# A change to a kernel

A Trainium2 kernel in Tile. Each change is traced through the code before it is run; then its result is given, and at the end why.

## The inputs

The reference program's inputs, by name, type and shape:

~~~text
L0_attn_x: float32 [4, 512, 128]
L0_attn_w_qkv: float32 [384, 128]
L0_attn_b_qkv: float32 [384]
L0_attn_w_out: float32 [128, 128]
L0_attn_b_out: float32 [128]
L0_ffn_Wg: float32 [128, 8]
L0_ffn_W1: float32 [8, 128, 256]
L0_ffn_b1: float32 [8, 256]
L0_ffn_W2: float32 [8, 256, 128]
L0_ffn_b2: float32 [8, 128]
L0_c: float32 [4, 128]
L0_wmod: float32 [128, 768]
L1_attn_Wq: float32 [128, 128]
L1_attn_Wk: float32 [128, 128]
L1_attn_Wv: float32 [128, 128]
L1_attn_Wo: float32 [128, 128]
L1_attn_bo: float32 [128]
L1_attn_betas: float32 [1, 4, 1, 1]
L1_attn_mem: float32 [4, 32, 32]
L1_attn_z: float32 [4, 32, 1]
L1_ffn_Wqkv: float32 [6, 128, 3072]
L1_ffn_q_scale: float32 [6, 64]
L1_ffn_k_scale: float32 [6, 64]
L1_ffn_Wo: float32 [6, 1024, 128]
L1_ffn_ln_g: float32 [6, 128]
L1_ffn_ln_b: float32 [6, 128]
L1_ffn_W1: float32 [6, 128, 682]
L1_ffn_b1: float32 [6, 682]
L1_ffn_W2: float32 [6, 341, 128]
L1_ffn_b2: float32 [6, 128]
L1_c: float32 [4, 128]
L1_wmod: float32 [128, 768]
~~~

## The kernel

This version passes the check below.

~~~python
from contextlib import ExitStack
import numpy as np
import concourse.bass as bass
import concourse.tile as tile
from concourse import mybir
from concourse._compat import with_exitstack
F32 = mybir.dt.float32
BF16 = mybir.dt.bfloat16
AF = mybir.ActivationFunctionType
ALU = mybir.AluOpType
AX = mybir.AxisListType
PSUM = bass.MemoryType.PSUM
B, S, D = 4, 512, 128
P = 128
NT = B * S
TB = S // P
H0, HD0 = 16, 8
KA = HD0 + 2
E, FH = 8, 256
H1, HD1 = 4, 32
DEPTH, HW, HDW, WIN = 6, 16, 64, 32
INNER = HW * HDW
NHP = HW // 2
DI = int(D * 4 * 2 / 3)
FCH = [(c * P, min(P, DI - c * P)) for c in range((DI + P - 1) // P)]
HALF = HDW // 2
GQ = 2 * WIN
GK = 3 * WIN
EPS = 1e-5
NEG = -1e30
@with_exitstack
def adaln_kernel(ctx: ExitStack, tc: tile.TileContext, a: dict):
    nc = tc.nc
    mm = nc.tensor.matmul
    tr = nc.tensor.transpose
    act = nc.scalar.activation
    vec, pool_e = nc.vector, nc.gpsimd
    const = ctx.enter_context(tc.tile_pool(name="const", bufs=1))
    state = ctx.enter_context(tc.tile_pool(name="state", bufs=1))
    ln = ctx.enter_context(tc.tile_pool(name="ln", bufs=2))
    def load(src, shape, name, pool=const, q=None, **kw):
        t = pool.tile(list(shape), F32, name=name, **kw)
        (q or nc.sync).dma_start(t, src)
        return t
    xT = [load(a["xT"][:, b * S : (b + 1) * S], [P, S], f"xT{b}", state) for b in range(B)]
    zT = [state.tile([P, S], F32, name=f"zT{b}") for b in range(B)]
    ident = load(a["ident"], [P, P], "ident")
    ident_b = const.tile([P, P], BF16, name="ident_b")
    vec.tensor_copy(ident_b, ident)
    cmask_b = const.tile([P, P], BF16, name="cmask_b")
    wmask_b = const.tile([P, 2, 4, GK], BF16, name="wmask_b")
    with tc.tile_pool(name="masks", bufs=1) as mp:
        vec.tensor_copy(cmask_b, load(a["cmask"], [P, P], "cmask_f", mp))
        pool_e.tensor_copy(wmask_b, load(a["wmask"], [P, 2, 4, GK], "wmask_f", mp))
    mean_w = const.tile([P, P], F32, name="mean_w")
    pool_e.memset(mean_w, 1.0 / D)
    ones_w = const.tile([P, P], F32, name="ones_w")
    pool_e.memset(ones_w, 1.0)
    mhalf = const.tile([P, 2 * HW], F32, name="mhalf")
    pool_e.memset(mhalf, -0.5)
    wl = ctx.enter_context(tc.tile_pool(name="wl", bufs=2))
    early = ctx.enter_context(ExitStack())
    w0 = early.enter_context(tc.tile_pool(name="w0", bufs=1))
    wa = early.enter_context(tc.tile_pool(name="wa", bufs=1))
    conds = [
        (load(a[f"c{n}T"], [P, B], f"cT{n}", wa), load(a[f"wmod{n}"], [P, 6 * D], f"wmod{n}", wa))
        for n in range(2)
    ]
    wqk = load(a["wqk0"], [P, 2, 4, P], "wqk0", w0)
    bqk = load(a["bqk0"], [P, 2, 4], "bqk0", w0)
    pos = load(a["pos0"], [P, 2, S], "pos0", w0, nc.scalar)
    wv = load(a["wv0"], [P, D], "wv0", w0)
    bv = w0.tile([P, D], F32, name="bv0")
    nc.sync.dma_start(bv, a["bv0"].broadcast_to([P, D]))
    wo0 = load(a["wo0"], [P, D], "wo0", w0)
    bo0 = load(a["bo0"], [P, 1], "bo0", w0)
    wg = load(a["wg"], [P, E], "wg", wa)
    ew1 = load(a["ew1"], [P, E, FH], "ew1", wa)
    ew2 = load(a["ew2"], [P, E, 2, D], "ew2", wa, nc.scalar)
    eb1 = load(a["eb1"], [P, E, 2], "eb1", wa)
    eb2 = load(a["eb2"], [E, D], "eb2", wa)
    sel = load(a["sel"], [E, E, P], "sel", wa)
    low = wa.tile([P, E, E], F32, name="low")
    nc.sync.dma_start(low, a["low"].broadcast_to([P, E, E]))
    wqkv1 = load(a["wqkv1"], [P, 3, D], "wqkv1", wa)
    wo1 = load(a["wo1"], [P, D], "wo1", wa)
    bo1 = load(a["bo1"], [P, 1], "bo1", wa)
    gb = wa.tile([P, H1], F32, name="gb1")
    nc.sync.dma_start(gb, a["betas"].broadcast_to([P, H1]))
    mz = wa.tile([P, D + H1], F32, name="mz")
    pool_e.memset(mz, 0.0)
    for h in range(H1):
        r = slice(h * HD1, (h + 1) * HD1)
        nc.sync.dma_start(mz[r, h * HD1 : (h + 1) * HD1], a["mem"][h])
        nc.sync.dma_start(mz[r, D + h : D + h + 1], a["z"][h])
    def load_layer(l):
        wqkv = load(a["Wqkv"][l], [P, 3 * INNER], "wqkv2", wl)
        wo = load(a["Wo"][l].rearrange("(h p) d -> p h d", p=P), [P, NHP, D], "wo2", wl)
        w1 = load(a["W1"][l], [P, 2 * DI], "w12", wl)
        w2 = wl.tile([P, len(FCH), D], F32, name="w22")
        for c, (r0, m) in enumerate(FCH):
            nc.sync.dma_start(w2[0:m, c, :], a["W2"][l, r0 : r0 + m, :])
        prm = load(a["prm"][l], [P, 9], "prm", wl)
        scl = wl.tile([P, 2, 2, HDW], F32, name="scl")
        for w, nm in enumerate(("q_scale", "k_scale")):
            row = a[nm][l : l + 1, :]
            nc.scalar.dma_start(scl[:, w, 0, :], row.broadcast_to([P, HDW]))
            nc.scalar.dma_start(scl[:, w, 1, 0:HALF], row[:, HALF:].broadcast_to([P, HALF]))
            nc.scalar.dma_start(scl[:, w, 1, HALF:], row[:, 0:HALF].broadcast_to([P, HALF]))
        return wqkv, wo, w1, w2, prm, scl
    layers = {0: load_layer(0)}
    rope = load(a["rope"], [P, 4, TB, HDW], "rope", const)
    def layernorm(src, ps, scale, bias, out):
        pm = ps.tile([P, S], F32, name="ln_ps", tag="small")
        mm(pm, mean_w, src, start=True, stop=True)
        xc = ln.tile([P, S], F32, name="ln_xc")
        vec.tensor_tensor(xc, src, pm, ALU.subtract)
        sq = ln.tile([P, S], F32, name="ln_sq")
        act(sq, xc, AF.Square)
        pv = ps.tile([P, S], F32, name="ln_ps", tag="small")
        for t in range(TB):
            mm(pv[:, t : t + 1], sq[:, t * P : (t + 1) * P], mean_w[:, 0:1], start=True, stop=True)
        rs = ln.tile([P, TB], F32, name="ln_rs")
        vec.tensor_scalar(rs, pv[:, 0:TB], EPS, None, ALU.add)
        rp = ln.tile([P, TB], F32, name="ln_rp")
        pool_e.tensor_tensor(rp, rs, mhalf[:, 0:TB], ALU.pow)
        dg = ln.tile([P, TB, P], F32, name="ln_dg")
        vec.tensor_tensor(
            dg,
            ident.unsqueeze(1).broadcast_to([P, TB, P]),
            rp.unsqueeze(2).broadcast_to([P, TB, P]),
            ALU.mult,
        )
        pb = ps.tile([P, S], F32, name="ln_ps", tag="small")
        mm(pb, ones_w, dg.rearrange("p t q -> p (t q)"), start=True, stop=True)
        xn = ln.tile([P, S], F32, name="ln_xn")
        vec.tensor_tensor(xn, xc, pb, ALU.mult)
        pool_e.tensor_scalar(out, xn, scale, bias, ALU.mult, ALU.add)
    def modulation(layer, ps):
        cT, wm = conds[layer]
        e = const.tile([P, B], F32, name=f"mod_e{layer}")
        act(e, cT, AF.Exp, scale=-1.0)
        vec.tensor_scalar(e, e, 1.0, None, ALU.add)
        vec.reciprocal(e, e)
        sl = const.tile([P, B], F32, name=f"mod_s{layer}")
        vec.tensor_tensor(sl, cT, e, ALU.mult)
        pm = ps.tile([P, S], F32, name="mod_ps", tag="small")
        for i in range(6):
            mm(pm[:, i * B : (i + 1) * B], wm[:, i * D : (i + 1) * D], sl, start=True, stop=True)
        mod = const.tile([P, 6, B], F32, name=f"mod{layer}")
        vec.tensor_copy(mod.rearrange("p s b -> p (s b)"), pm[:, 0 : 6 * B])
        for i in (1, 4):
            vec.tensor_scalar(mod[:, i, :], mod[:, i, :], 1.0, None, ALU.add)
        for i in (2, 5):
            g = mod[:, i, :]
            sg = const.tile([P, B], F32, name=f"mod_sg{layer}{i}")
            vec.tensor_scalar(sg, g, 0.0, 2.0, ALU.is_ge, ALU.mult)
            vec.tensor_scalar(sg, sg, -1.0, None, ALU.add)
            ab = const.tile([P, B], F32, name=f"mod_ab{layer}{i}")
            vec.scalar_tensor_tensor(ab, g, -1.0, g, ALU.mult, ALU.max)
            vec.tensor_scalar(ab, ab, 0.25, None, ALU.max)
            vec.tensor_tensor(g, sg, ab, ALU.mult)
        return mod
    def col(mod, i, b):
        return mod[:, i, b : b + 1]
    def pipeline(units, stages):
        last = max(lag for _, lag in stages)
        for i in range(len(units) + last):
            for f, lag in stages:
                if 0 <= i - lag < len(units):
                    f(units[i - lag])
    class Causal:
        def __init__(self, pools, qb, q, k, v, o, rs):
            self.ps_s, self.ps_t, self.work = pools
            self.qb, self.kl = qb, (qb + 1) * P
            self.q, self.k, self.v, self.o, self.rs = q, k, v, o, rs
        def scores(self):
            qb, kl = self.qb, self.kl
            s = self.ps_s.tile([P, S], F32, name="ca_s")
            mm(s[:, :kl], self.q, self.k[:, :kl], start=True, stop=False)
            mm(s[:, qb * P : kl], ident_b, cmask_b, start=False, stop=True)
            nm = self.work.tile([P, 1], F32, name="ca_nm", bufs=4)
            vec.reduce_max(nm, s[:, :kl], axis=AX.X, negate=True)
            self.p = self.work.tile([P, S], F32, name="ca_p", bufs=4)
            act(self.p[:, :kl], s[:, :kl], AF.Exp, bias=nm, accum_out=self.rs)
        def turn(self):
            kl = self.kl
            t = self.ps_t.tile([P, S], F32, name="ca_t")
            for kb in range(self.qb + 1):
                tr(t[:, kb * P : (kb + 1) * P], self.p[:, kb * P : (kb + 1) * P], ident)
            self.pt = self.work.tile([P, S], F32, name="ca_pt", bufs=3)
            vec.tensor_copy(self.pt[:, :kl], t[:, :kl])
        def values(self):
            for kb in range(self.qb + 1):
                mm(
                    self.o,
                    self.pt[:, kb * P : (kb + 1) * P],
                    self.v[:, kb, :],
                    start=(kb == 0),
                    stop=(kb == self.qb),
                )
    with ExitStack() as ph:
        io = ph.enter_context(tc.tile_pool(name="io0", bufs=2))
        work = ph.enter_context(tc.tile_pool(name="work0", bufs=2))
        ps = ph.enter_context(tc.tile_pool(name="ps0", bufs=1, space=PSUM))
        ps_s = ph.enter_context(tc.tile_pool(name="ps0s", bufs=3, space=PSUM))
        ps_t = ph.enter_context(tc.tile_pool(name="ps0t", bufs=2, space=PSUM))
        ps_o = ph.enter_context(tc.tile_pool(name="ps0o", bufs=2, space=PSUM))
        mod0 = modulation(0, ps)
        qks = (float(1.0 / np.sqrt(np.float32(HD0))), 1.0)
        bqs = w0.tile([P, 4], F32, name="bqs0")
        vec.tensor_scalar(bqs, bqk[:, 0, :], qks[0], None, ALU.mult)
        add = w0.tile([P, 2, 4, S], F32, name="add0")
        for w in range(2):
            for j in range(4):
                bc = bqs[:, j : j + 1] if w == 0 else bqk[:, 1, j : j + 1]
                pool_e.tensor_scalar(add[:, w, j, :], pos[:, w, :], bc, 1.0, ALU.add, ALU.mult)
        def project(b):
            hT = io.tile([P, S], F32, name="hT0")
            layernorm(xT[b], ps, col(mod0, 1, b), col(mod0, 0, b), hT)
            qk = io.tile([P, 2, 4, S], F32, name="qk0")
            for w in range(2):
                for j in range(4):
                    pp = ps.tile([P, S], F32, name="pp0", tag="small")
                    mm(pp, wqk[:, w, j, :], hT, start=True, stop=True)
                    vec.scalar_tensor_tensor(
                        qk[:, w, j, :], pp, qks[w], add[:, w, j, :], ALU.mult, ALU.add
                    )
            pv = ps.tile([P, S], F32, name="pv0", tag="small")
            for t in range(TB):
                mm(pv[:, t * P : (t + 1) * P], hT[:, t * P : (t + 1) * P], wv, start=True, stop=True)
            v = io.tile([P, TB, D], F32, name="v0")
            vec.tensor_tensor(
                v,
                pv.rearrange("p (t d) -> p t d", t=TB),
                bv.unsqueeze(1).broadcast_to([P, TB, D]),
                ALU.add,
            )
            return qk, v, io.tile([P, S], F32, name="oT0")
        def merge(b, qb, o, rs, oT):
            rr = work.tile([P, H0], F32, name="rr0", bufs=3)
            vec.reciprocal(rr, rs)
            on = work.tile([P, H0, HD0], F32, name="on0")
            vec.tensor_tensor(
                on,
                o.rearrange("p (h d) -> p h d", h=H0),
                rr.unsqueeze(2).broadcast_to([P, H0, HD0]),
                ALU.mult,
            )
            to = ps_t.tile([P, S], F32, name="ca_t")
            tr(to[:, 0:P], on.rearrange("p h d -> p (h d)"), ident)
            nc.scalar.copy(oT[:, qb * P : (qb + 1) * P], to[:, 0:P])
            if qb == TB - 1:
                py = ps.tile([P, S], F32, name="py0", tag="small")
                mm(py, wo0, oT, start=True, stop=True)
                y = io.tile([P, S], F32, name="y0", bufs=1)
                vec.tensor_scalar(y, py, bo0, col(mod0, 2, b), ALU.add, ALU.mult)
                pool_e.tensor_tensor(xT[b], xT[b], y, ALU.add)
        proj, outs = {0: project(0)}, {}
        def head0(unit):
            b, qb, h = unit
            if h == 0:
                outs[b, qb] = (
                    ps_o.tile([P, D], F32, name="o0"),
                    work.tile([P, H0], F32, name="rs0", bufs=3),
                )
                if qb == TB - 1 and b + 1 < B:
                    proj[b + 1] = project(b + 1)
            qk, v, _ = proj[b]
            o, rs = outs[b, qb]
            i, j = divmod(h, 4)
            g = slice(32 * i, 32 * i + KA)
            hd = slice(h * HD0, (h + 1) * HD0)
            heads[unit] = Causal(
                (ps_s, ps_t, work),
                qb,
                qk[g, 0, j, qb * P : (qb + 1) * P],
                qk[g, 1, j, :],
                v[:, :, hd],
                o[:, hd],
                rs[:, h : h + 1],
            )
            heads[unit].scores()
        def tail0(unit):
            b, qb, h = unit
            heads.pop(unit).values()
            if h == H0 - 1:
                merge(b, qb, *outs.pop((b, qb)), proj[b][2])
        heads = {}
        pipeline(
            [(b, qb, h) for b in range(B) for qb in range(TB) for h in range(H0)],
            [(head0, 0), (lambda unit: heads[unit].turn(), 2), (tail0, 3)],
        )
    with ExitStack() as ph:
        io = ph.enter_context(tc.tile_pool(name="io0f", bufs=2))
        work = ph.enter_context(tc.tile_pool(name="work0f", bufs=3))
        ps = ph.enter_context(tc.tile_pool(name="ps0f", bufs=2, space=PSUM))
        ps_h = ph.enter_context(tc.tile_pool(name="ps0h", bufs=2, space=PSUM))
        ps_b = ph.enter_context(tc.tile_pool(name="ps0b", bufs=2, space=PSUM))
        ps_o = ph.enter_context(tc.tile_pool(name="ps0fo", bufs=2, space=PSUM))
        for b in range(B):
            hT = io.tile([P, S], F32, name="hT0f")
            layernorm(xT[b], ps, col(mod0, 4, b), col(mod0, 3, b), hT)
            pl = ps.tile([P, S], F32, name="pl", tag="small")
            for t in range(TB):
                mm(pl[:, t * E : (t + 1) * E], hT[:, t * P : (t + 1) * P], wg, start=True, stop=True)
            pl3 = pl[:, 0 : TB * E].rearrange("p (t e) -> p t e", t=TB)
            nm = work.tile([P, TB], F32, name="r_nm")
            vec.reduce_max(nm, pl3, axis=AX.X, negate=True)
            ex = work.tile([P, TB, E], F32, name="r_ex")
            vec.tensor_tensor(ex, pl3, nm.unsqueeze(2).broadcast_to([P, TB, E]), ALU.add)
            act(ex, ex, AF.Exp)
            rank = work.tile([P, TB * E], F32, name="r_rank")
            cmp = work.tile([P, TB, E, E], F32, name="r_cmp")
            eq = work.tile([P, TB, E, E], F32, name="r_eq")
            for t in range(TB):
                other = ex[:, t, :].unsqueeze(1).broadcast_to([P, E, E])
                own = ex[:, t, :].unsqueeze(2).broadcast_to([P, E, E])
                vec.tensor_tensor(cmp[:, t], other, own, ALU.is_gt)
                vec.tensor_tensor(eq[:, t], other, own, ALU.is_equal)
                vec.tensor_tensor(eq[:, t], eq[:, t], low, ALU.mult)
            cf = cmp.rearrange("p t e f -> p (t e f)")
            vec.tensor_tensor(cf, cf, eq.rearrange("p t e f -> p (t e f)"), ALU.add)
            vec.reduce_sum(rank, cmp.rearrange("p t e f -> p (t e) f"), axis=AX.X)
            exf = ex.rearrange("p t e -> p (t e)")
            vec.scalar_tensor_tensor(exf, rank, 1.5, exf, ALU.is_lt, ALU.mult)
            sm = work.tile([P, TB], F32, name="r_sm")
            vec.reduce_sum(sm, ex, axis=AX.X)
            vec.reciprocal(sm, sm)
            vec.tensor_tensor(ex, ex, sm.unsqueeze(2).broadcast_to([P, TB, E]), ALU.mult)
            pt = ps.tile([P, S], F32, name="r_pt", tag="small")
            for t in range(TB):
                tr(pt[0:E, t * P : (t + 1) * P], ex[:, t, :], ident)
            sT = io.tile([E, S], F32, name="sT")
            nc.scalar.copy(sT, pt[0:E, :])
            po = ps_o.tile([P, S], F32, name="po")
            mm(po, eb2, sT, start=True, stop=False)
            for e in range(E):
                pb = ps_b.tile([P, S], F32, name="pb")
                mm(pb, sel[:, e, :], sT, start=True, stop=True)
                for c in range(2):
                    p1 = ps_h.tile([P, S], F32, name="p1")
                    mm(p1, ew1[:, e, c * P : (c + 1) * P], hT, start=True, stop=True)
                    h1 = work.tile([P, S], F32, name="h1")
                    act(h1, p1, AF.Relu, bias=eb1[:, e, c : c + 1])
                    hs = work.tile([P, S], F32, name="hs")
                    vec.tensor_tensor(hs, h1, pb, ALU.mult)
                    mm(po, ew2[:, e, c, :], hs, start=False, stop=(e == E - 1 and c == 1))
            vec.scalar_tensor_tensor(xT[b], po, col(mod0, 5, b), xT[b], ALU.mult, ALU.add)
    with ExitStack() as ph:
        io = ph.enter_context(tc.tile_pool(name="io1", bufs=2))
        work = ph.enter_context(tc.tile_pool(name="work1", bufs=2))
        ps = ph.enter_context(tc.tile_pool(name="ps1", bufs=1, space=PSUM))
        ps_s = ph.enter_context(tc.tile_pool(name="ps1s", bufs=2, space=PSUM))
        ps_t = ph.enter_context(tc.tile_pool(name="ps1t", bufs=2, space=PSUM))
        ps_o = ph.enter_context(tc.tile_pool(name="ps1o", bufs=2, space=PSUM))
        mod1 = modulation(1, ps)
        g1 = wa.tile([P, H1], F32, name="g1")
        act(g1, gb, AF.Exp, scale=-1.0)
        vec.tensor_scalar(g1, g1, 1.0, None, ALU.add)
        vec.reciprocal(g1, g1)
        g1c = wa.tile([P, H1], F32, name="g1c")
        vec.tensor_scalar(g1c, g1, -1.0, 1.0, ALU.mult, ALU.add)
        def project(b):
            hT = io.tile([P, S], F32, name="hT1")
            layernorm(xT[b], ps, col(mod1, 1, b), col(mod1, 0, b), hT)
            qk = io.tile([P, 2, S], F32, name="qk1")
            for w in range(2):
                pp = ps.tile([P, S], F32, name="pp1", tag="small")
                mm(pp, wqkv1[:, w, :], hT, start=True, stop=True)
                nc.scalar.copy(qk[:, w, :], pp)
            pv = ps.tile([P, S], F32, name="pv1", tag="small")
            for t in range(TB):
                ts = slice(t * P, (t + 1) * P)
                mm(pv[:, ts], hT[:, ts], wqkv1[:, 2, :], start=True, stop=True)
            v = io.tile([P, TB, D], F32, name="v1")
            vec.tensor_copy(v.rearrange("p t d -> p (t d)"), pv)
            sq = io.tile([P, S], F32, name="sq1")
            vec.tensor_scalar(sq, qk[:, 0, :], 0.0, None, ALU.min)
            act(sq, sq, AF.Exp)
            vec.scalar_tensor_tensor(sq, qk[:, 0, :], 0.0, sq, ALU.max, ALU.add)
            return qk, v, io.tile([P, S], F32, name="oT1"), sq
        def merge(b, qb, o, rs, oT, sq):
            pm = ps_o.tile([P, D + H1], F32, name="pm1", bufs=1)
            mm(pm, sq[:, qb * P : (qb + 1) * P], mz, start=True, stop=True)
            ra = work.tile([P, H1], F32, name="ra1")
            vec.reciprocal(ra, rs)
            vec.tensor_tensor(ra, ra, g1c, ALU.mult)
            rm = work.tile([P, H1], F32, name="rm1")
            vec.tensor_scalar(rm, pm[:, D : D + H1], 1e-6, None, ALU.add)
            vec.reciprocal(rm, rm)
            vec.tensor_tensor(rm, rm, g1, ALU.mult)
            oa = work.tile([P, H1, HD1], F32, name="oa1")
            vec.tensor_tensor(
                oa,
                o.rearrange("p (h d) -> p h d", h=H1),
                ra.unsqueeze(2).broadcast_to([P, H1, HD1]),
                ALU.mult,
            )
            om = work.tile([P, H1, HD1], F32, name="om1")
            vec.tensor_tensor(
                om,
                pm[:, 0:D].rearrange("p (h d) -> p h d", h=H1),
                rm.unsqueeze(2).broadcast_to([P, H1, HD1]),
                ALU.mult,
            )
            vec.tensor_tensor(oa, oa, om, ALU.add)
            to = ps_t.tile([P, S], F32, name="ca_t")
            tr(to[:, 0:P], oa.rearrange("p h d -> p (h d)"), ident)
            nc.scalar.copy(oT[:, qb * P : (qb + 1) * P], to[:, 0:P])
            if qb == TB - 1:
                py = ps.tile([P, S], F32, name="py1", tag="small")
                mm(py, wo1, oT, start=True, stop=True)
                y = io.tile([P, S], F32, name="y1")
                vec.tensor_scalar(y, py, bo1, col(mod1, 2, b), ALU.add, ALU.mult)
                pool_e.tensor_tensor(xT[b], xT[b], y, ALU.add)
                layernorm(xT[b], ps, col(mod1, 4, b), col(mod1, 3, b), zT[b])
        proj, outs = {0: project(0)}, {}
        def head1(unit):
            b, qb, h = unit
            if h == 0:
                outs[b, qb] = (
                    ps_o.tile([P, D], F32, name="o1"),
                    work.tile([P, H1], F32, name="rs1", bufs=3),
                )
                if qb == TB - 1 and b + 1 < B:
                    proj[b + 1] = project(b + 1)
            qk, v = proj[b][:2]
            o, rs = outs[b, qb]
            r = slice(h * HD1, (h + 1) * HD1)
            heads[unit] = Causal(
                (ps_s, ps_t, work),
                qb,
                qk[r, 0, qb * P : (qb + 1) * P],
                qk[r, 1, :],
                v[:, :, r],
                o[:, r],
                rs[:, h : h + 1],
            )
            heads[unit].scores()
        def tail1(unit):
            b, qb, h = unit
            heads.pop(unit).values()
            if h == H1 - 1:
                merge(b, qb, *outs.pop((b, qb)), *proj[b][2:])
        heads = {}
        pipeline(
            [(b, qb, h) for b in range(B) for qb in range(TB) for h in range(H1)],
            [(head1, 0), (lambda unit: heads[unit].turn(), 2), (tail1, 3)],
        )
    early.close()
    with ExitStack() as ph:
        qkp = ph.enter_context(tc.tile_pool(name="qkp", bufs=2))
        ktp = ph.enter_context(tc.tile_pool(name="ktp", bufs=3))
        work = ph.enter_context(tc.tile_pool(name="work2", bufs=2))
        att = ph.enter_context(tc.tile_pool(name="att", bufs=3))
        ps_a = ph.enter_context(tc.tile_pool(name="ps2a", bufs=2, space=PSUM))
        ps = ph.enter_context(tc.tile_pool(name="ps2", bufs=2, space=PSUM))
        ps_t = ph.enter_context(tc.tile_pool(name="ps2t", bufs=2, space=PSUM))
        for l in range(DEPTH):
            wqkv, wo, w1, w2, prm, scl = layers.pop(l)
            if l + 1 < DEPTH:
                layers[l + 1] = load_layer(l + 1)
            rt = wl.tile([P, 4, TB, HDW], F32, name="rt")
            for k in range(4):
                pool_e.tensor_tensor(
                    rt[:, k],
                    rope[:, k],
                    scl[:, k // 2, k % 2, :].unsqueeze(1).broadcast_to([P, TB, HDW]),
                    ALU.mult,
                )
            blocks = [(b, t) for b in range(B) for t in range(TB)]
            live, units = {}, {}
            def rotate(n, w):
                b, t = blocks[n]
                if w == 0:
                    d = live[n] = {"qr": [None, None]}
                    if t == 0:
                        xs = work.tile([P, WIN + S], F32, name="xs", tag="xs")
                        pool_e.memset(xs[:, 0 : WIN + 1], 0.0)
                        nc.scalar.copy(xs[0:64, WIN:], zT[b][0:64, :])
                        nc.scalar.copy(xs[64:P, WIN + 1 :], zT[b][64:P, 0 : S - 1])
                        d["xs"] = xs
                        d["oT"] = [work.tile([P, 4, S], F32, name="oT2", bufs=3) for _ in range(2)]
                    else:
                        d["xs"], d["oT"] = live[n - 1]["xs"], live[n - 1]["oT"]
                    d["ss"] = att.tile([P, 2 * HW], F32, name="ss")
                    d["rn"] = att.tile([P, 2 * HW], F32, name="rn")
                d = live[n]
                hs = slice(w * HW, (w + 1) * HW)
                ss, rn = d["ss"][:, hs], d["rn"][:, hs]
                lhs = d["xs"][:, WIN + t * P : WIN + (t + 1) * P]
                pq = ps_a.tile([P, 2, S], F32, name="pq", tag="pa")
                for c in range(2):
                    c0 = w * INNER + c * S
                    mm(pq[:, c, :], lhs, wqkv[:, c0 : c0 + S], start=True, stop=True)
                pqh = pq.rearrange("p c (h d) -> p (c h) d", d=HDW)
                t2 = work.tile([P, HW, HDW], F32, name="t2")
                act(t2, pqh, AF.Square)
                vec.reduce_sum(ss, t2, axis=AX.X)
                vec.tensor_scalar(ss, ss, 1e-24, None, ALU.max)
                pool_e.tensor_tensor(rn, ss, mhalf[:, hs], ALU.pow)
                qn = work.tile([P, HW, HDW], F32, name="qn")
                vec.tensor_tensor(qn, pqh, rn.unsqueeze(2).broadcast_to([P, HW, HDW]), ALU.mult)
                t1 = work.tile([P, HW, HDW], F32, name="t1")
                vec.tensor_tensor(
                    t1, qn, rt[:, 2 * w, t, :].unsqueeze(1).broadcast_to([P, HW, HDW]), ALU.mult
                )
                for lo, hi in ((0, HALF), (HALF, 0)):
                    pool_e.tensor_tensor(
                        t2[:, :, lo : lo + HALF],
                        qn[:, :, hi : hi + HALF],
                        rt[:, 2 * w + 1, t, lo : lo + HALF].unsqueeze(1).broadcast_to([P, HW, HALF]),
                        ALU.mult,
                    )
                pool_e.tensor_tensor(t1, t1, t2, ALU.add)
                d["qr"][w] = t1.rearrange("p h d -> p (h d)")
            def turn_qk(n):
                d = live[n]
                qT = qkp.tile([P, NHP, P], F32, name="qT")
                kT = ktp.tile([P, NHP, WIN + P], F32, name="kT")
                if blocks[n][1] == 0:
                    pool_e.memset(kT[:, :, 0:WIN], 0.0)
                else:
                    nc.scalar.copy(kT[:, :, 0:WIN], live[n - 1]["kT"][:, :, P : P + WIN])
                for w, dst in ((0, qT), (1, kT[:, :, WIN:])):
                    for u in range(2):
                        pt = ps_t.tile([P, 4, P], F32, name="pt2", tag="pt")
                        for x in range(4):
                            hp = 4 * u + x
                            tr(pt[:, x, :], d["qr"][w][:, hp * P : (hp + 1) * P], ident)
                        nc.scalar.copy(dst[:, 4 * u : 4 * u + 4, :], pt)
                d["qT"], d["kT"], d["v"] = qT, kT, [None, None]
            def project_v(n, g):
                d = live[n]
                k0 = blocks[n][1] * P + g * GQ
                pv = ps_a.tile([P, 2, S], F32, name="pv2", tag="pa")
                for c in range(2):
                    c0 = 2 * INNER + c * S
                    mm(pv[0:GK, c, :], d["xs"][:, k0 : k0 + GK], wqkv[:, c0 : c0 + S], start=True, stop=True)
                v = att.tile([GK, INNER], F32, name="v2", bufs=2)
                nc.scalar.copy(v, pv[0:GK].rearrange("p c n -> p (c n)"))
                d["v"][g] = v
            def local_scores(unit):
                n, g, u = unit
                if g == 0 and u == 0:
                    turn_qk(n)
                    if n + 1 < len(blocks):
                        rotate(n + 1, 0)
                if g == 1 and u == 0 and n + 1 < len(blocks):
                    rotate(n + 1, 1)
                d, q0 = live[n], g * GQ
                first = 1 if blocks[n][1] == 0 and g == 0 else 0
                s = ps.tile([P, 4, GK], F32, name="s2", tag="small")
                mm(s, ident_b, wmask_b[:, first], start=True, stop=False, skip_group_check=True)
                for x in range(4):
                    for h2 in range(2):
                        r = slice(64 * h2, 64 * h2 + 64)
                        mm(
                            s[r, x, :],
                            d["qT"][r, 4 * u + x, q0 : q0 + GQ],
                            d["kT"][r, 4 * u + x, q0 : q0 + GK],
                            start=False,
                            stop=(x == 3),
                            skip_group_check=True,
                        )
                nm = att.tile([P, 4], F32, name="nm2")
                vec.reduce_max(nm, s, axis=AX.X, negate=True)
                p = att.tile([P, 4, GK], F32, name="p2")
                sm = att.tile([P, 4], F32, name="sm2")
                for x in range(4):
                    act(p[:, x, :], s[:, x, :], AF.Exp, bias=nm[:, x : x + 1], accum_out=sm[:, x : x + 1])
                vec.reciprocal(sm, sm)
                vec.tensor_tensor(p, p, sm.unsqueeze(2).broadcast_to([P, 4, GK]), ALU.mult)
                units[unit] = p
            def local_turn(unit):
                n, g, u = unit
                if u == 0:
                    project_v(n, g)
                p = units[unit]
                pp = ps_t.tile([P, 4, P], F32, name="pp2", tag="pt")
                for x in range(4):
                    tr(pp[0:GK, x, :], p[:, x, :], ident)
                pT = att.tile([GK, 4, P], F32, name="pT2")
                vec.tensor_copy(pT, pp[0:GK])
                units[unit] = pT
            def local_values(unit):
                n, g, u = unit
                d, pT = live[n], units.pop(unit)
                b, t = blocks[n]
                k0 = t * P + g * GQ
                po = ps_t.tile([P, 4, GQ], F32, name="po2", tag="pt")
                for x in range(4):
                    for h2 in range(2):
                        h0 = (2 * (4 * u + x) + h2) * HDW
                        mm(
                            po[64 * h2 : 64 * h2 + 64, x, :],
                            d["v"][g][:, h0 : h0 + HDW],
                            pT[:, x, 64 * h2 : 64 * h2 + 64],
                            start=True,
                            stop=True,
                        )
                vec.tensor_copy(d["oT"][u][:, :, k0 : k0 + GQ], po)
                if t == TB - 1 and g == 1 and u == 1:
                    py = ps.tile([P, S], F32, name="py2", tag="small")
                    for hp in range(NHP):
                        mm(
                            py,
                            wo[:, hp, :],
                            d["oT"][hp // 4][:, hp % 4, :],
                            start=(hp == 0),
                            stop=(hp == NHP - 1),
                        )
                    vec.tensor_tensor(zT[b], zT[b], py, ALU.add)
            rotate(0, 0)
            rotate(0, 1)
            pipeline(
                [(n, g, u) for n in range(len(blocks)) for g in range(2) for u in range(2)],
                [(local_scores, 0), (local_turn, 1), (local_values, 2)],
            )
            def normed(b):
                xs = work.tile([P, S], F32, name="xsf", tag="xs")
                pool_e.memset(xs[64:P, 0:1], 0.0)
                nc.scalar.copy(xs[0:64, :], zT[b][0:64, :])
                nc.scalar.copy(xs[64:P, 1:], zT[b][64:P, 0 : S - 1])
                xn = work.tile([P, S], F32, name="xnf")
                layernorm(xs, ps, prm[:, 6:7], prm[:, 7:8], xn)
                live[b] = xn
            def feed(b):
                xn = live[b]
                py = ps_t.tile([P, S], F32, name="pyf", tag="pt")
                for c, (r0, m) in enumerate(FCH):
                    ph1 = ps_a.tile([P, 2, S], F32, name="phf", tag="pa")
                    for w in range(2):
                        mm(ph1[0:m, w, :], w1[:, w * DI + r0 : w * DI + r0 + m], xn, start=True, stop=True)
                    ge = work.tile([P, S], F32, name="ge")
                    act(ge[0:m], ph1[0:m, 1, :], AF.Gelu, bias=prm[0:m, 3 + c : 4 + c])
                    vec.scalar_tensor_tensor(
                        ge[0:m], ph1[0:m, 0, :], prm[0:m, c : c + 1], ge[0:m], ALU.add, ALU.mult
                    )
                    mm(py, w2[0:m, c, :], ge[0:m], start=(c == 0), stop=(c == len(FCH) - 1))
                vec.scalar_tensor_tensor(zT[b], py, prm[:, 8:9], zT[b], ALU.add, ALU.add)
            pipeline(list(range(B)), [(normed, 0), (feed, 1)])
        for b in range(B):
            vec.scalar_tensor_tensor(xT[b], zT[b], col(mod1, 5, b), xT[b], ALU.mult, ALU.add)
            nc.sync.dma_start(a["outT"][:, b * S : (b + 1) * S], xT[b])
def _constants():
    f = np.float32
    i, j = np.arange(P)[:, None], np.arange(P)[None, :]
    cmask = np.where(j <= i, 0.0, NEG).astype(f)
    q, k = (np.arange(P) % GQ)[:, None], np.arange(GK)[None, :]
    band = (q <= k) & (k <= q + WIN)
    wm = np.stack([np.where(band, 0.0, NEG), np.where(band & (k >= WIN), 0.0, NEG)], 1)
    wmask = np.broadcast_to(wm[:, :, None, :], (P, 2, 4, GK)).astype(f)
    pos = np.zeros((P, 2, S), f)
    t = np.arange(S, dtype=f)
    for g in range(4):
        pos[32 * g + HD0, 0], pos[32 * g + HD0 + 1, 0] = 1.0, -t
        pos[32 * g + HD0, 1], pos[32 * g + HD0 + 1, 1] = t, 1.0
    sel = np.zeros((E, E, P), f)
    sel[np.arange(E), np.arange(E)] = 1.0
    low = (np.arange(E)[None, :] < np.arange(E)[:, None]).astype(f)[None]
    half = np.arange(0, HDW, 2, dtype=f)
    inv_freq = (f(1.0) / f(10000.0) ** (half / f(HDW))).astype(f)
    fr = (t[:, None] * inv_freq[None, :]).astype(f)
    fr = np.concatenate([fr, fr], -1)
    base = ((half + f(0.4 * HDW)) / f(1.4 * HDW)).astype(f)
    power = ((t - f(S // 2)) / f(WIN // 2)).astype(f)
    sc = (base[None, :] ** power[:, None]).astype(f)
    sc = np.concatenate([sc, sc], -1)
    sign = np.where(np.arange(HDW) < HDW // 2, f(-1.0), f(1.0))
    tabs = [np.cos(fr) * sc * f(8.0), np.sin(fr) * sign * sc * f(8.0), np.cos(fr) / sc, np.sin(fr) * sign / sc]
    rope = np.stack([x.astype(f).reshape(TB, P, HDW).transpose(1, 0, 2) for x in tabs], 1)
    return {"ident": np.eye(P, dtype=f), "cmask": cmask, "wmask": wmask, "pos0": pos, "sel": sel, "low": low, "rope": rope}
def _layout(i):
    f = np.float32
    o = _constants()
    o["xT"] = i["L0_attn_x"].reshape(NT, D).T
    for n in range(2):
        o[f"c{n}T"] = i[f"L{n}_c"].T
        o[f"wmod{n}"] = i[f"L{n}_wmod"]
    w, bq = i["L0_attn_w_qkv"], i["L0_attn_b_qkv"]
    wqk, bqk = np.zeros((D, 2, 4, P), f), np.zeros((P, 2, 4), f)
    for x in range(2):
        for h in range(H0):
            g, j = divmod(h, 4)
            r = slice(x * D + h * HD0, x * D + (h + 1) * HD0)
            wqk[:, x, j, 32 * g : 32 * g + HD0] = w[r].T
            bqk[32 * g : 32 * g + HD0, x, j] = bq[r]
    o["wqk0"], o["bqk0"] = wqk, bqk
    o["wv0"], o["bv0"] = w[2 * D :].T, bq[None, 2 * D :]
    o["wo0"], o["bo0"] = i["L0_attn_w_out"].T, i["L0_attn_b_out"][:, None]
    o["wg"] = i["L0_ffn_Wg"]
    o["ew1"] = i["L0_ffn_W1"].transpose(1, 0, 2)
    o["ew2"] = i["L0_ffn_W2"].reshape(E, 2, P, D).transpose(2, 0, 1, 3)
    o["eb1"] = i["L0_ffn_b1"].reshape(E, 2, P).transpose(2, 0, 1)
    o["eb2"] = i["L0_ffn_b2"]
    o["wqkv1"] = np.stack([i[f"L1_attn_W{x}"].T for x in "qkv"], 1)
    o["wo1"], o["bo1"] = i["L1_attn_Wo"].T, i["L1_attn_bo"][:, None]
    o["betas"], o["mem"], o["z"] = i["L1_attn_betas"].reshape(1, H1), i["L1_attn_mem"], i["L1_attn_z"]
    for n in ("Wqkv", "q_scale", "k_scale", "Wo", "W1", "W2"):
        o[n] = i[f"L1_ffn_{n}"]
    prm = np.zeros((DEPTH, P, 9), f)
    for c, (r0, m) in enumerate(FCH):
        prm[:, :m, c] = i["L1_ffn_b1"][:, r0 : r0 + m]
        prm[:, :m, 3 + c] = i["L1_ffn_b1"][:, DI + r0 : DI + r0 + m]
    prm[:, :, 6], prm[:, :, 7], prm[:, :, 8] = i["L1_ffn_ln_g"], i["L1_ffn_ln_b"], i["L1_ffn_b2"]
    o["prm"] = prm
    return {k: np.ascontiguousarray(v) for k, v in o.items()}
def kernel(**inputs):
    import concourse.bacc as bacc
    from concourse.bass_utils import run_bass_kernel_spmd
    arrays = _layout({k: np.asarray(v) for k, v in inputs.items()})
    nc = bacc.Bacc("TRN2", target_bir_lowering=False, num_devices=1)
    args = {
        k: nc.dram_tensor(f"in_{k}_dram", v.shape, mybir.dt.from_np(v.dtype), kind="ExternalInput").ap()
        for k, v in arrays.items()
    }
    args["outT"] = nc.dram_tensor("out_0_dram", (D, NT), F32, kind="ExternalOutput").ap()
    with tile.TileContext(nc) as tc:
        adaln_kernel(tc, args)
    r = run_bass_kernel_spmd(nc, [{f"in_{k}_dram": v for k, v in arrays.items()}], core_ids=[0])
    return np.ascontiguousarray(r.results[0]["out_0_dram"].T).reshape(B, S, D)
~~~

## The check

Each version is built for the chip and then run in the instruction-level simulator with its race detector on. The run must end, and the outputs must be finite and agree with the reference within bounds. A version can fail by a data race, a semaphore race, a deadlock, NaN or inf, wrong values, a read of memory that it has not written, or a refusal by the build. The simulator fills memory that was never written with NaN and refuses most reads of bytes that still belong to an earlier tile. Tile gives a tile its slot at its first write; tiles of one tag take their slots in the order in which the code first writes them, while other ready work may be reordered; a deadlock over slots is found when the kernel is built.

## Change 1, to the kernel above

~~~diff
--- before.py
+++ after.py
@@ -58,7 +58,7 @@
     pool_e.memset(ones_w, 1.0)
     mhalf = const.tile([P, 2 * HW], F32, name="mhalf")
     pool_e.memset(mhalf, -0.5)
-    wl = ctx.enter_context(tc.tile_pool(name="wl", bufs=2))
+    wls = [ctx.enter_context(tc.tile_pool(name="wl0", bufs=1))]
     early = ctx.enter_context(ExitStack())
     w0 = early.enter_context(tc.tile_pool(name="w0", bufs=1))
     wa = early.enter_context(tc.tile_pool(name="wa", bufs=1))
@@ -94,6 +94,7 @@
         nc.sync.dma_start(mz[r, h * HD1 : (h + 1) * HD1], a["mem"][h])
         nc.sync.dma_start(mz[r, D + h : D + h + 1], a["z"][h])
     def load_layer(l):
+        wl = wls[l % 2]
         wqkv = load(a["Wqkv"][l], [P, 3 * INNER], "wqkv2", wl)
         wo = load(a["Wo"][l].rearrange("(h p) d -> p h d", p=P), [P, NHP, D], "wo2", wl)
         w1 = load(a["W1"][l], [P, 2 * DI], "w12", wl)
@@ -204,8 +205,7 @@
         work = ph.enter_context(tc.tile_pool(name="work0", bufs=2))
         ps = ph.enter_context(tc.tile_pool(name="ps0", bufs=1, space=PSUM))
         ps_s = ph.enter_context(tc.tile_pool(name="ps0s", bufs=3, space=PSUM))
-        ps_t = ph.enter_context(tc.tile_pool(name="ps0t", bufs=2, space=PSUM))
-        ps_o = ph.enter_context(tc.tile_pool(name="ps0o", bufs=2, space=PSUM))
+        ps_o = ph.enter_context(tc.tile_pool(name="ps0o", bufs=1, space=PSUM))
         mod0 = modulation(0, ps)
         qks = (float(1.0 / np.sqrt(np.float32(HD0))), 1.0)
         bqs = w0.tile([P, 4], F32, name="bqs0")
@@ -219,8 +219,8 @@
             hT = io.tile([P, S], F32, name="hT0")
             layernorm(xT[b], ps, col(mod0, 1, b), col(mod0, 0, b), hT)
             qk = io.tile([P, 2, 4, S], F32, name="qk0")
-            for w in range(2):
-                for j in range(4):
+            for j in range(4):
+                for w in range(2):
                     pp = ps.tile([P, S], F32, name="pp0", tag="small")
                     mm(pp, wqk[:, w, j, :], hT, start=True, stop=True)
                     vec.scalar_tensor_tensor(
@@ -229,67 +229,103 @@
             pv = ps.tile([P, S], F32, name="pv0", tag="small")
             for t in range(TB):
                 mm(pv[:, t * P : (t + 1) * P], hT[:, t * P : (t + 1) * P], wv, start=True, stop=True)
-            v = io.tile([P, TB, D], F32, name="v0")
-            vec.tensor_tensor(
-                v,
-                pv.rearrange("p (t d) -> p t d", t=TB),
-                bv.unsqueeze(1).broadcast_to([P, TB, D]),
-                ALU.add,
-            )
-            return qk, v, io.tile([P, S], F32, name="oT0")
-        def merge(b, qb, o, rs, oT):
-            rr = work.tile([P, H0], F32, name="rr0", bufs=3)
-            vec.reciprocal(rr, rs)
-            on = work.tile([P, H0, HD0], F32, name="on0")
-            vec.tensor_tensor(
-                on,
-                o.rearrange("p (h d) -> p h d", h=H0),
-                rr.unsqueeze(2).broadcast_to([P, H0, HD0]),
-                ALU.mult,
-            )
-            to = ps_t.tile([P, S], F32, name="ca_t")
-            tr(to[:, 0:P], on.rearrange("p h d -> p (h d)"), ident)
-            nc.scalar.copy(oT[:, qb * P : (qb + 1) * P], to[:, 0:P])
-            if qb == TB - 1:
-                py = ps.tile([P, S], F32, name="py0", tag="small")
-                mm(py, wo0, oT, start=True, stop=True)
-                y = io.tile([P, S], F32, name="y0", bufs=1)
-                vec.tensor_scalar(y, py, bo0, col(mod0, 2, b), ALU.add, ALU.mult)
-                pool_e.tensor_tensor(xT[b], xT[b], y, ALU.add)
-        proj, outs = {0: project(0)}, {}
-        def head0(unit):
-            b, qb, h = unit
-            if h == 0:
-                outs[b, qb] = (
-                    ps_o.tile([P, D], F32, name="o0"),
-                    work.tile([P, H0], F32, name="rs0", bufs=3),
+            v = io.tile([P, TB, H0 + 3, HD0 + 1], F32, name="v0")
+            pool_e.memset(v[:, :, H0:, :], 0.0)
+            pool_e.memset(v[:, :, 0:H0, HD0 : HD0 + 1], 1.0)
+            for t in range(TB):
+                vec.tensor_tensor(
+                    v[:, t, 0:H0, 0:HD0],
+                    pv[:, t * P : (t + 1) * P].rearrange("p (h d) -> p h d", h=H0),
+                    bv.rearrange("p (h d) -> p h d", h=H0),
+                    ALU.add,
                 )
-                if qb == TB - 1 and b + 1 < B:
-                    proj[b + 1] = project(b + 1)
-            qk, v, _ = proj[b]
-            o, rs = outs[b, qb]
-            i, j = divmod(h, 4)
-            g = slice(32 * i, 32 * i + KA)
-            hd = slice(h * HD0, (h + 1) * HD0)
-            heads[unit] = Causal(
-                (ps_s, ps_t, work),
-                qb,
-                qk[g, 0, j, qb * P : (qb + 1) * P],
-                qk[g, 1, j, :],
-                v[:, :, hd],
-                o[:, hd],
-                rs[:, h : h + 1],
-            )
-            heads[unit].scores()
-        def tail0(unit):
-            b, qb, h = unit
-            heads.pop(unit).values()
-            if h == H0 - 1:
-                merge(b, qb, *outs.pop((b, qb)), proj[b][2])
-        heads = {}
+            v = v.rearrange("p t h d -> p t (h d)")
+            return qk, v
+        proj, peak, sums = {}, {}, {}
+        def maxima(unit):
+            b, j = unit
+            if b not in proj:
+                proj[b] = project(b)
+            qk = proj[b][0]
+            nm = work.tile([P, 4, TB], F32, name="nm0", bufs=3)
+            for qb in range(TB):
+                kl = (qb + 1) * P
+                for gp in range(2):
+                    s = ps_s.tile([P, 2, S], F32, name="s0", tag="s")
+                    for x in range(2):
+                        r = slice(32 * (2 * gp + x), 32 * (2 * gp + x) + 32)
+                        mm(s[:, x, :kl], qk[r, 0, j, qb * P : kl], qk[r, 1, j, :kl], start=True, stop=False)
+                    for x in range(2):
+                        mm(s[:, x, qb * P : kl], ident_b, cmask_b, start=False, stop=True)
+                    vec.reduce_max(nm[:, 2 * gp : 2 * gp + 2, qb], s[:, :, :kl], axis=AX.X, negate=True)
+            peak[unit] = nm
+        def shift(unit):
+            b, j = unit
+            pt = ps.tile([P, S], F32, name="nt0", tag="small")
+            tr(pt[0 : 4 * TB, 0:P], peak.pop(unit).rearrange("p g t -> p (g t)"), ident)
+            nt = work.tile([4 * TB, P], F32, name="ntS", bufs=2)
+            vec.tensor_copy(nt, pt[0 : 4 * TB, 0:P])
+            qk = proj[b][0]
+            for g in range(4):
+                nc.sync.dma_start(
+                    qk[32 * g + KA : 32 * g + KA + 1, 0, j, :].rearrange("p (t q) -> p t q", t=TB),
+                    nt[g * TB : (g + 1) * TB, :],
+                )
+        def outputs(unit):
+            b, j = unit
+            qk, v = proj[b]
+            o = ps_o.tile([P, S], F32, name="o0")
+            for kb in range(TB):
+                k0 = kb * P
+                n = S - k0
+                for gp in range(2):
+                    s = ps_s.tile([P, 2, S], F32, name="s0", tag="s")
+                    for x in range(2):
+                        r = slice(32 * (2 * gp + x), 32 * (2 * gp + x) + 32)
+                        mm(s[:, x, :n], qk[r, 1, j, k0 : k0 + P], qk[r, 0, j, k0:], start=True, stop=False)
+                    for x in range(2):
+                        mm(s[:, x, 0:P], cmask_b, ident_b, start=False, stop=True)
+                    p = work.tile([P, 2, S], F32, name="p0", bufs=3)
+                    act(p[:, :, :n], s[:, :, :n], AF.Exp)
+                    for x in range(2):
+                        g = 2 * gp + x
+                        mm(
+                            o[32 * g : 32 * g + 32, k0:],
+                            v[:, kb, (4 * g + j) * (HD0 + 1) : (4 * g + j) * (HD0 + 1) + 32],
+                            p[:, x, :n],
+                            start=(kb == 0),
+                            stop=(kb == TB - 1),
+                            skip_group_check=True,
+                        )
+            oS = work.tile([P, S], F32, name="oS0", bufs=4)
+            vec.tensor_copy(oS, o)
+            sums[unit] = oS
+            if j == 3:
+                merge(b)
+        def merge(b):
+            os_ = [sums.pop((b, j)) for j in range(4)]
+            oT = work.tile([P, S], F32, name="oT0", bufs=1)
+            for t in range(TB):
+                ts = slice(t * P, (t + 1) * P)
+                pt = ps.tile([P, 4, P], F32, name="ot0", tag="small")
+                for j in range(4):
+                    tr(pt[:, j, :], os_[j][:, ts], ident)
+                pg = pt.rearrange("p j (g e) -> p g j e", g=4)
+                rr = work.tile([P, 4, 4, 1], F32, name="rr0")
+                vec.reciprocal(rr, pg[:, :, :, HD0 : HD0 + 1])
+                on = work.tile([P, 4, 4, HD0], F32, name="on0")
+                vec.tensor_tensor(on, pg[:, :, :, 0:HD0], rr.broadcast_to([P, 4, 4, HD0]), ALU.mult)
+                to = ps.tile([P, S], F32, name="to0", tag="small")
+                tr(to[:, 0:P], on.rearrange("p g j d -> p (g j d)"), ident)
+                nc.scalar.copy(oT[:, ts], to[:, 0:P])
+            py = ps.tile([P, S], F32, name="py0", tag="small")
+            mm(py, wo0, oT, start=True, stop=True)
+            y = io.tile([P, S], F32, name="y0", bufs=1)
+            vec.tensor_scalar(y, py, bo0, col(mod0, 2, b), ALU.add, ALU.mult)
+            pool_e.tensor_tensor(xT[b], xT[b], y, ALU.add)
         pipeline(
-            [(b, qb, h) for b in range(B) for qb in range(TB) for h in range(H0)],
-            [(head0, 0), (lambda unit: heads[unit].turn(), 2), (tail0, 3)],
+            [(b, j) for b in range(B) for j in range(4)],
+            [(maxima, 0), (shift, 0), (outputs, 2)],
         )
     with ExitStack() as ph:
         io = ph.enter_context(tc.tile_pool(name="io0f", bufs=2))
@@ -450,6 +486,7 @@
         )
     early.close()
     with ExitStack() as ph:
+        wls.append(ph.enter_context(tc.tile_pool(name="wl1", bufs=1)))
         qkp = ph.enter_context(tc.tile_pool(name="qkp", bufs=2))
         ktp = ph.enter_context(tc.tile_pool(name="ktp", bufs=3))
         work = ph.enter_context(tc.tile_pool(name="work2", bufs=2))
@@ -461,7 +498,7 @@
             wqkv, wo, w1, w2, prm, scl = layers.pop(l)
             if l + 1 < DEPTH:
                 layers[l + 1] = load_layer(l + 1)
-            rt = wl.tile([P, 4, TB, HDW], F32, name="rt")
+            rt = wls[l % 2].tile([P, 4, TB, HDW], F32, name="rt")
             for k in range(4):
                 pool_e.tensor_tensor(
                     rt[:, k],
@@ -657,6 +694,7 @@
     for g in range(4):
         pos[32 * g + HD0, 0], pos[32 * g + HD0 + 1, 0] = 1.0, -t
         pos[32 * g + HD0, 1], pos[32 * g + HD0 + 1, 1] = t, 1.0
+        pos[32 * g + KA, 1] = 1.0
     sel = np.zeros((E, E, P), f)
     sel[np.arange(E), np.arange(E)] = 1.0
     low = (np.arange(E)[None, :] < np.arange(E)[:, None]).astype(f)[None]
~~~

### Trace

1. Hunks in order.
- Pool `wl` (bufs=2) becomes a list `wls` holding `wl0` (bufs=1).
- `load_layer` picks `wls[l % 2]`.
- Phase 0 drops `ps_t`, and `ps_o` goes to bufs=1.
- The `project` loops are swapped.
- `v0` becomes [P, 4, 19, 9]. The per-head `Causal` units give way to `maxima`, `shift`, `outputs` and a per-batch `merge`, with tags `s`, `small` and `o0`.
- `wl1` opens in the last phase, and `rt` follows `wls`.
- `pos[32g+KA, 1] = 1.0` is added.

2. PSUM in phase 0. `s0` is [P, 2, 512] fp32, 4096 B, two banks, and bufs=3 gives 6. `small` takes 1 and `o0` takes 1, so 8 of 8. `ot0` is 4*128*4 = 2048 B, one bank. Each `s[:, x, :]` is exactly one bank.

3. Can the single `small` slot lock up? In `layernorm`, `pm` is last read before `pv` is written, and `pv` before `pb`. `nt0` is copied at once. In `merge`, `ot0` is read by `vec.reciprocal` and `vec.tensor_tensor`; only then does the transpose of `on` write `to0`. `to0` is read by the copy before the next `ot0`. No two must live together.

4. The shift row. In rows 32g+10..32g+31 `wqk`, `bqk` and `pos[:, 0]` are zero, so q there is 0. For k, row 10 is now 1 and rows 11..31 are 0. `maxima` contracts 32 rows: 8 head rows, the two position rows giving k - q, then 0*1. All 32 rows are written, because the `scalar_tensor_tensor` covers P partitions. The K=32 slices start at 0, 32, 64 and 96, which are legal row groups.

5. `maxima`, first trip (qb=0, gp=0): kl=128. Two start matmuls go to separate banks, then `ident_b`/`cmask_b` adds the mask on columns 0:128. Last trip qb=3: kl=512, mask on 384:512. `reduce_max` takes [P, 2, kl] to nm[:, 2gp:2gp+2, qb], shape [P, 2]. All 16 columns of `nm0` are written after 4*2 trips.

6. Do different row tiles write one bank concurrently? In a pair, x=0 and x=1 are in different banks. The mask matmul that shares a bank uses all 128 rows, so it cannot run beside a 32-row tile of the same array in one tiling mode. A reused `s0` slot waits for its reader. Nothing is left unordered there.

7. `shift`: [128, 16] transposes to pt[0:16, 0:128], whose row is g*4+t. The copy makes `ntS`. The DMA source nt[4g:4g+4, :] is [4, 128]; the destination is one row viewed as [1, 4, 128]. Both hold 512 elements in the order t, q. The destination keeps dim 0 as one partition and steps inside the row, so the partition rule of the Trainium skill's "DMA: Bandwidth & Descriptors" page is kept. Would the builder object to [1, 4, 128] against [4, 128]? No printed line shows a check of unit dimensions, so this stays a small open risk.

8. Is that DMA ordered? `maxima` of the same j reads row 10 of q before it, and `outputs` reads it after. Both touch the tile `qk0` through ordinary accesses, from which Tile derives the WAR and RAW waits. `maxima` for j+1 touches another j.

9. `outputs`: stationary k block [32, 128], moving q [32, n], so s is [key, query] with -max added. The mask `mm(s[:, x, 0:P], cmask_b, ident_b)` gives cmask[q, k] at [k, q], the required transpose. kb=0: n=512; kb=1: n=384; kb=3: n=128. Queries before the block are omitted, and those after the diagonal block need no mask. Exponents are near or below 0, and masked entries are -1e30, giving 0.

10. `o` accumulation. Quadrant g gets M=32 rows. kb=0 with start clears that bank × quadrant and writes all 512 columns; later kb add on k0:. By the Trainium skill's "PSUM — Partial Sum Buffer", groups in different quadrants of one bank are independent, so four starts do not harm each other. The output starts 0, 32, 64 and 96 are column tiles. The stop flag at kb=3 covers only 384:512; `skip_group_check=True` is set, as on the mask group of `s2`, whose final stops also cover only part of the columns.

11. The `v0` slice: the largest start is 15*9=135, end 167, within 171. Head columns 0..7 come from `pv` plus `bv`, column 8 is 1.0, and entries from H0 on are zero. Every byte is written. Rows 9..31 of each quadrant hold other heads' finite sums; row 8 holds the row sum. No NaN source appears.

12. `merge`: pt[q, j, 32g+e] is viewed as [p, g, j, e], three free dims. `rr` [P, 4, 4, 1] is broadcast on the last dim. `on` flattens to (g j d), head 4g+j, matching `wo0`'s rows. The `tensor_tensor` has one PSUM input. The row sum is positive, since the maximum's term is about 1. `rr.broadcast_to` is called straight on a tile, where older lines go through `unsqueeze` first; the last dim is 1, so the shape is sound.

13. Slots over the pipeline. Trip i=0: project(0), maxima and shift of (0,0). i=2: outputs (0,0). i=4: project(1) takes the second `qk0` while outputs (0,2) and (0,3) still follow. i=8: project(2) takes batch 0's slot; outputs (0,3) and its merge were issued at i=5. `oS0` has 4 slots, filled by j=0..3, and merge reads all four before (1,0) needs one. The last trip i=17 runs outputs (3,3) and merge(3). No cycle.

14. SBUF in phase 0, rough: state 16 K, const 9 K, `ln` 16.5 K, `wl0` 26 K, `w0` 26 K, `wa` 30 K, io 44.4 K (`qk0` 32 K, `v0` 5.5 K), work 25 K. About 193 K against 208 K, well clear.

15. `wls`: load_layer(0) uses index 0. The loop at l=0 calls load_layer(1) after `wl1` was appended. Load 2 goes to `wl0` after all of layer 0's uses are in the code, and load 3 to `wl1` after layer 1's. `rt` alternates the same way. `wl1` lies where closed pools were; their releases order it. The final phase total equals the old two-slot total. No leftover use of the outer name `wl` remains.

16. Weighing: no certain fault was found. The riskiest new access is the DMA that puts -max into q row 32g+10; its `rearrange("p (t q) -> p t q", t=TB)` and the tile's own dependencies close order and layout. What remains is builder strictness about shapes (step 7). The forecast is that the version passes.

Verdict before the run: it passes the check (chance of passing: 82 in 100).

### Result

The version passed the check. It also gave the right result on a Trainium2 chip.

## Why change 1 passed

A near version produced NaN or inf:

~~~text
NonfiniteError: dt.float32@s0_471_set:[[1024, 128], [1, 1024]]_acted has 1495 nonfinite elements, 1.140594482421875%
~~~

From that version to this one:

~~~diff
--- before.py
+++ after.py
@@ -283,16 +283,9 @@
                     for x in range(2):
                         r = slice(32 * (2 * gp + x), 32 * (2 * gp + x) + 32)
-                        mm(s[:, x, :n], qk[r, 1, j, k0 : k0 + P], qk[r, 0, j, k0:], start=True, stop=True)
+                        mm(s[:, x, :n], qk[r, 1, j, k0 : k0 + P], qk[r, 0, j, k0:], start=True, stop=False)
+                    for x in range(2):
+                        mm(s[:, x, 0:P], cmask_b, ident_b, start=False, stop=True)
                     p = work.tile([P, 2, S], F32, name="p0", bufs=3)
                     act(p[:, :, :n], s[:, :, :n], AF.Exp)
-                    pool_e.affine_select(
-                        p[:, :, 0:P],
-                        p[:, :, 0:P],
-                        pattern=[[0, 2], [1, P]],
-                        compare_op=ALU.is_ge,
-                        fill=0.0,
-                        base=0,
-                        channel_multiplier=-1,
-                    )
                     for x in range(2):
                         g = 2 * gp + x
~~~

The easiest place to break was the diagonal block in `outputs`. The shift row subtracts each query's maximum over its causal keys, so it does not bound future keys. The position rows add k - q, up to 127 inside a 128-key block, while fp32 `exp` overflows near 88.7.

The passing code adds the mask in PSUM first: `mm(s[:, x, 0:P], cmask_b, ident_b, start=False, stop=True)`. Future keys then enter `AF.Exp` at about -1e30 and leave as 0.

The near version ran `act` on unmasked scores and zeroed `p` afterwards with `affine_select`. Its message names the activation of an `s0` tile with shape [128, 1024], so n = 512 and kb = 0. It counts 1495 nonfinite elements, 1.14% of 131072. Pairs with k - q of at least 89 number 780 per head, 1560 for two; at least 90 gives 1482. The reported count lies between them, which fits overflow by the position term; the content scores move the exact edge.

The deciding rule comes from the code's arithmetic and the message: the check rejects inf in an activation's result (`_acted`), even if a later fill would remove it.

The trace in hindsight. The forecast was right. Step 9 decided it: it found the mask transposed correctly and added before `Exp`, with masked entries "giving 0". It did not spell out that k - q reaches 127 in the diagonal block, which is why that order matters. The counts recompute: 8 PSUM banks, `v0` slice end 167 of 171, 16 `nm0` columns, last trip i=17. The pass settles the doubt left open in step 7, whether the builder accepts a [4, 128] source against a [1, 4, 128] destination; the chip run also gave the right result with that DMA.

To carry over. When a softmax takes its maximum over the causal keys alone, check that the mask reaches the scores before `Exp`, and compute how far a position term can lift future keys above that maximum; zeroing after `Exp` comes too late for a check that rejects inf in an activation's result.
